# A change to a kernel

A Trainium2 kernel in raw Bass. Each change is traced through the code before it is run; then its result is given, and at the end why.

## The inputs

From the reference program:

~~~python
kernel_name = 'mk_gnn_resnorm_d2_gnn_r8_558a12'
~~~

The reference program's inputs, by name, type and shape:

~~~text
x: float32 [6250, 64]
src: int32 [200000]
dst: int32 [200000]
edge_type_50: int32 [200000]
L0_gnn_relation_emb: float32 [50, 64]
L0_gnn_fc_w: float32 [64, 128]
L0_gnn_fc_b: float32 [64]
L1_gnn_initial_weight: float32 [64, 64]
L1_gnn_w_ih: float32 [12288, 4096]
L1_gnn_w_hh: float32 [12288, 4096]
L1_gnn_b_ih: float32 [12288]
L1_gnn_b_hh: float32 [12288]
~~~

## The kernel

This version passes the check below. Parts that the changes do not touch are left out, as marked.

~~~python
from contextlib import ExitStack
import concourse.bass as bass
from concourse import mybir
ALU = mybir.AluOpType
ACT = mybir.ActivationFunctionType
AX = mybir.AxisListType.X
F32 = mybir.dt.float32
BF16 = mybir.dt.bfloat16
I32 = mybir.dt.int32
P = 128
NODES = 125
BIG = float(2.0 ** 100)
# ... lines 13 to 20 stand in the diff
    return bass.ds(start, n)
def loop(eng, lo, hi, step=1):
    return eng.bass.Fori(lo, hi, step, engines=(eng.engine,), hint_back_edge=True)
def wait(eng, sem, value):
    if isinstance(value, int) and value <= 0:
        return
    eng.wait_ge(sem, value)
def wait_tick(eng, tick, sem, value):
# ... lines 29 to 31 left out
    eng.sem_inc(tick, 1)
class Chain:
    def __init__(self, eng, sem, tick=None):
        self.eng, self.sem, self.tick, self.base, self.n = eng, sem, tick, 0, 0
    def __call__(self, ins):
        self.n += 1
        ins.then_inc(self.sem, 1)
        self.eng.wait_ge(self.sem, self.base + self.n)
    def mark(self, ins):
        self.n += 1
        ins.then_inc(self.sem, 1)
    def sync(self):
        self.eng.wait_ge(self.sem, self.base + self.n)
    def loop(self, hi, step, per, body):
        assert hi % step == 0
        before = self.base + self.n
        with loop(self.eng, 0, hi - step + 1, step) as i0:
            self.base, self.n = i0 * per + before, 0
            body(i0, step)
            self.eng.sem_inc(self.tick, 1)
            assert self.n == per * step, (self.n, per)
        self.base, self.n = before + hi * per, 0
def blocks_from(eng, table, i0, n, top, each):
    words = -(-n // each)
# ... lines 56 to 75 left out
    before = link.base + link.n if link else 0
# ... lines 77 to 82 left out
        link.base, link.n = (n - UNROLL) * PER_GROUP + before, 0
    steps(n, LAG, lambda u: tuple(u < lag for lag in LAGS))
PER_GROUP = 7
def gnn_kernel(nc, x, src, dst, typ, relT, fc_w, fc_b, w_ih, w_hh, h_col, h_mat, b_ih, b_hh, out):
    N, C = x.shape
    E = src.shape[0]
    R = relT.shape[1]
    NB = N // NODES
# ... lines 91 to 106 stand in the diff
    NGD = -(-(-(-E // GE)) // 8) * 8
    GP = NGD // 4
    GLAST = E // GE
    TD = NGD * KT
    W = 128
# ... lines 112 to 116 left out
    PIECES = ROUNDS * KC
    RING = 4
    BATCH = 8
    PA = 64
# ... lines 121 to 133 stand in the diff
    GW = 4
    GN = NG // 4
    TW = C + 1 + R
    MAX_NEAR = -(-NB // GW)
    NBW = MAX_NEAR * GW
    CHUNKS = T1 // P
# ... lines 140 to 146 stand in the diff
        def sb(name, shape, dt=F32):
# ... lines 148 to 155 stand in the diff
        lo_d = nc.dram_tensor("lo_d", (2, NG, GE), BF16).ap()
        list_lo_d = nc.dram_tensor("list_lo_d", (LC * P, P), BF16).ap()
        list_tab_d = nc.dram_tensor("list_tab_d", (2, LC * P), I32).ap()
        gate_d = nc.dram_tensor("gate_d", (2 * RC, 512), F32).ap()
        iota_f = sb("iota_f", [P, 832])
        iota_b = sb("iota_b", [P, 256], BF16)
        part_f = sb("part_f", [P, 1])
# ... lines 163 to 177 left out
        fcb = sb("fcb", [C, 1])
        rel = sb("rel", [C, R])
# ... lines 180 to 186 stand in the diff
        fc_ld = sem("fc_ld")
        piece_ld = [sem(f"piece_ld{i}") for i in range(RING)]
        PIECES_BEFORE, IDX_BEFORE = PIECES // RING * 16, 3 * 16
        scattered = [sem(f"scattered{h}") for h in range(2)]
        with ExitStack() as ph:
            def sb1(name, shape, dt=F32):
                return ph.enter_context(nc.sbuf_tensor(name, shape, dt))
# ... lines 194 to 197 left out
            iota_i = sb1("iota_i", [P, 832], I32)
            part_i = sb1("part_i", [P, 1], I32)
            tri = sb1("tri", [P, P])
            ones = sb1("ones", [P, P])
            idx_i = sb1("idx_i", [PS, 3, ES], I32)
            blk_i = sb1("blk_i", [PS, ES], I32)
# ... lines 204 to 223 stand in the diff
            end_group = sb1("end_group", [P, NB])
            gb = sb1("gb", [P, NG])
# ... lines 226 to 234 left out
            blank = sb1("blank", [P, P], I32)
            zero_row = sb1("zero_row", [P, W])
# ... lines 237 to 241 left out
            sign = both[:].rearrange("p a b -> p (a b)")[:, 0:4 * wide].rearrange("p (s w) -> p s w", s=4)
            place = both[:].rearrange("p a b -> p (a b)")[:, 4 * wide:5 * wide]
            assert 5 * wide <= 2 * 4 * GE
            lowest = sb1("lowest", [GP, 4])
# ... lines 246 to 252 stand in the diff
            sw_f = sb1("sw_f", [P, 1])
            deg = sb1("deg", [P, NB])
# ... lines 255 to 264 left out
            dv, blank_st, grp_set = map(sem1, ("dv", "blank_st", "grp_set"))
            cnt_rdy, pre_rdy, row_rdy, dst_up = map(sem1, ("cnt_rdy", "pre_rdy", "row_rdy", "dst_up"))
# ... lines 267 to 269 left out
            dtick1 = tick
            blk_rdy, side_rdy, run_rdy, sign_rdy, sign_used = map(
# ... lines 272 to 282 stand in the diff
                for i, v in enumerate((src, dst, typ)):
                    sp.dma_start(idx_i[:, i, :], v.rearrange("(p t) -> p t", p=PS)).then_inc(idx_ld, 16)
# ... lines 285 to 296 left out
                sp.wait_ge(const_rdy, 1)
                sp.dma_start(rec_d.rearrange("(a p) e -> p a e", p=P), blank[:].unsqueeze(1).broadcast_to([P, CHUNKS, P])
# ... lines 299 to 306 stand in the diff
                        n = min(GP, GLAST - c * GP)
                        sp.dma_start(t[0:n, c, :], v[c * GP * GE:(c * GP + n) * GE].rearrange("(p e) -> p e", e=GE)
                                     ).then_inc(grp_ld, 16)
                    n = E - GLAST * GE
                    sp.dma_start(t[GLAST - 3 * GP:GLAST - 3 * GP + 1, 3, 0:n],
                                 v[GLAST * GE:E].rearrange("(p e) -> p e", p=1)).then_inc(grp_ld, 16)
# ... lines 313 to 319 left out
            def _(pool):
                pool.iota(iota_i[:], pattern=[[1, 832]], base=0, channel_multiplier=0).then_inc(iota_rdy, 1)
                pool.iota(part_i[:], pattern=[[0, 1]], base=0, channel_multiplier=1).then_inc(iota_rdy, 1)
                pool.wait_ge(iota_rdy, 2)
                pool.memset(arena[96:P, 0:2 * SORT].bitcast(F32), FILL).then_inc(iota_rdy, 1)
                pool.wait_ge(iota_rdy, 3)
                pool.memset(sort_b[0:96, ES:SORT].bitcast(F32), FILL).then_inc(iota_rdy, 1)
                pool.wait_ge(iota_rdy, 4)
                pool.memset(grp_dst[:], PAD_DST).then_inc(grp_set, 1)
                pool.memset(grp_src[:], 0).then_inc(grp_set, 1)
# ... lines 330 to 346 stand in the diff
                act.activation(idx_i[:, 1, :], idx_i[:, 1, :], ACT.Copy, bias=float(DST_LEAD)).then_inc(dst_up, 1)
                act.wait_ge(blk_rdy, 1)
                for b in range(NB):
                    act.activation(junk_b[:], blk_b[:], ACT.Sign, bias=half_off[0:PS, b:b + 1],
                                   accum_out=sides[:, b:b + 1]).then_inc(side_rdy, 1)
# ... lines 352 to 362 left out
                evacuate(0)
                act.wait_ge(run_rdy, 1)
# ... lines 365 to 372 stand in the diff
                for s in range(2):
                    act.wait_ge(gate_st[s], ROUNDS // 2 * 64)
# ... lines 375 to 423 left out
            def _(dve):
# ... lines 425 to 434 left out
                block_of(blk_i[:], idx_i[:, 0, :])
                link(dve.tensor_copy(blk_b[:], blk_i[:]))
# ... lines 437 to 444 stand in the diff
                link(dve.scalar_tensor_tensor(out=idx_i[:, 2, :], in0=idx_i[:, 0, :], scalar=6, in1=idx_i[:, 2, :],
                                              op0=ALU.logical_shift_left, op1=ALU.bitwise_or))
# ... lines 447 to 452 left out
                link.mark(dve.tensor_scalar(ident_f[:], iota_f[:, 0:P], part_f[:], None, ALU.is_equal))
                link.mark(dve.tensor_scalar(tri[:], iota_f[:, 0:P], part_f[:], None, ALU.is_gt))
# ... lines 455 to 465 stand in the diff
                    while k:
                        one, two = (v[:, lo:lo + n].rearrange("p (a s k) -> p a s k", s=2, k=k) for v in (a, b))
# ... lines 468 to 478 left out
                    m *= 2
# ... lines 480 to 491 stand in the diff
                    m *= 2
# ... lines 493 to 502 left out
                link(dve.tensor_tensor_scan(end_group[:], ones[:, 0:NB], n_groups[:], 0.0, ALU.mult, ALU.add))
# ... lines 504 to 538 stand in the diff
                dve.sem_inc(grp_rdy, 1)
                link(dve.tensor_copy(grp_hi, grp_src[:]))
                dve.sem_inc(grp_rdy, 1)
# ... lines 542 to 554 left out
                link(dve.tensor_tensor(highest[:], highest[:], lowest[:], ALU.subtract))
# ... lines 556 to 562 stand in the diff
                                              op0=ALU.mult, op1=ALU.add))
# ... lines 564 to 572 left out
                    hots(s, s)
# ... lines 574 to 579 stand in the diff
                        link(dve.scalar_tensor_tensor(out=gb[:], in0=iota_f[:, 0:NG], scalar=end_group[:, ds(b0 + b, 1)],
# ... lines 581 to 610 left out
                def listed(b0, n):
                    for b in range(n):
                        end = end_tile[:, ds(b0 + b, 1)]
                        link.mark(dve.tensor_scalar(list_add[:, 0], list_no[:], end, n_tiles[:, ds(b0 + b, 1)],
                                                    ALU.is_ge, ALU.mult))
                        link.mark(dve.tensor_scalar(list_add[:, 1], list_no[:], end, left_up[:, ds(b0 + b, 1)],
                                                    ALU.is_ge, ALU.mult))
                        link(dve.scalar_tensor_tensor(out=list_b[:], in0=list_no[:], scalar=end, in1=list_b[:],
                                                      op0=ALU.is_ge, op1=ALU.add))
                        link.mark(dve.tensor_tensor(list_t[:], list_t[:], list_add[:, 0], ALU.add))
                        link(dve.tensor_tensor(list_left[:], list_left[:], list_add[:, 1], ALU.add))
# ... lines 622 to 650 left out
        NW = NG // 2 + 4
# ... lines 652 to 658 left out
        class Project:
# ... lines 660 to 697 left out
            def take(self, eng, take, i):
                lo, hi = cuts4[i]
                eng.wait_ge(self.made, i + 1)
                take(lo, hi, self.ps_a[:, i % 2, 0:hi - lo, 0:self.cols]).then_inc(self.taken, 1)
        class Tables:
# ... lines 703 to 711 left out
            def vector(self, dve, link):
                for half, (lo, hi) in enumerate(((0, half_cut), (half_cut, NB))):
                    dve.wait_ge(self.project.taken, len(cuts4) // 2 if half == 0 else len(cuts4))
                    a = self.a_all[:, lo:hi, 0:R]
                    dve.tensor_copy(tab[:, lo:hi, SC:SC + R], self.a_all[:, lo:hi, R:2 * R]).then_inc(self.tab_rdy, 1)
# ... lines 717 to 727 left out
            def sync(self, sp):
                for half, (lo, hi) in enumerate(((0, half_cut), (half_cut, NB))):
                    sp.wait_ge(self.tab_rdy, half + 1)
                    sp.dma_start(tab_d[self.hop][DST_LEAD + lo * NODES:DST_LEAD + hi * NODES].rearrange("(b p) w -> p b w", p=NODES),
                                 tab[0:NODES, lo:hi, :]
                                 ).then_inc(self.tab_st, 16)
                sp.wait_ge(self.tab_st, 32)
# ... lines 735 to 938 left out
        for hop in range(2):
            with ExitStack() as ph:
# ... lines 941 to 1091 left out
                with nc.Block() as block:
# ... lines 1093 to 1160 left out
                        def spread(g, p):
                            wait(pe, score_rdy, g + 1)
                            wait(pe, masked_rdy, g - 1)
                            for k in range(KT):
                                mm = pe.transpose(ps_s[:, p, k * P:(k + 1) * P],
                                                  score[:, p, k:k + 1].broadcast_to([P, P]), ident_f[:])
                            mm.then_inc(s_spread, 1)
# ... lines 1168 to 1238 left out
                    def _(dve):
# ... lines 1240 to 1244 left out
                        def body(i, u, stages, _):
# ... lines 1246 to 1291 left out
                            if stages[0]:
                                wait(dve, lo_in[u % 2], rows_in(i, u))
                                dve.sem_inc(dtick, 1)
                                with dve.bass.Fori(0, sweeps, 1, engines=(dve.engine,)) as t:
                                    dve.wait_ge(gathered, sweeps * i + (t + past))
                                    dve.tensor_scalar(hot_near[:, u % 2].rearrange("p b e -> p (b e)"), lo_wide[:, u % 8, 1, :],
                                                      node_code[:, ds(t, 1)], None, ALU.is_equal).then_inc(near_rdy, 1)
                            if stages[7]:
# ... lines 1300 to 1303 left out
                                dve.sem_inc(dtick, 1)
# ... lines 1305 to 1311 left out
                        dve.sem_inc(dtick, 1)
        with ExitStack() as ph:
# ... lines 1314 to 1358 left out
            with ExitStack() as st:
                x_rdy, parts_rdy, y_st, dvy = map(seml, ("x_rdy", "parts_rdy", "y_st", "dvy"))
                times_w = Project(st, "y", x0, weight, C, C, x_rdy)
                with nc.Block() as block:
                    @block.vector
                    def _(dve):
                        link = Chain(dve, dvy)
                        left = iter(range(len(cuts4)))
# ... lines 1367 to 1378 left out
                        for n, (lo, hi) in enumerate(halves):
# ... lines 1380 to 1383 left out
                            dve.sem_inc(x_rdy, 1)
# ... lines 1385 to 1425 left out
            lo_in = piece_ld[0:3]
            AHEAD = 5
            NP = NGD - JG
            LG = LT // KT
            pool_after = {q * (LT_IT // 2) // 8 - 1: q for q in range(1, 8)}
            with nc.Block() as block:
                @block.sync
                def _(sp):
                    sweeps = sp.value_load(n_sweeps[0:1, 0:1], min_val=1, max_val=NB // 2 + 1)
                    def list_rows(w, it, m):
                        n = w * LG + it * LG_IT + m
                        wait_tick(sp, tick, hot_rdy, n + 1)
                        sp.dma_start(list_lo[:, m % 3, :], list_lo_d.rearrange("(g k) e -> g (k e)", k=KT)[ds(it * LG_IT + m, 1), :]
                                     .broadcast_to([P, GE])).then_inc(lo_in[m % 3], 16)
                    with loop(sp, 0, sweeps) as w:
                        with loop(sp, 0, ITS) as it:
                            for h in range(2):
                                wait_tick(sp, tick, summed, w * NP + it * 8 + (h * 4 - 4 + AHEAD))
                                sp.dma_start(stage_idx[:, h, :], src_cols[:, ds(it * 8 + (JG + h * 4), 4), :]
# ... lines 1445 to 1452 stand in the diff
                                     x0[0:NODES, lo:hi, :]).then_inc(out_st, 16)
                    sp.wait_ge(out_st, 32)
                @block.gpsimd
                def _(pool):
                    sweeps = pool.value_load(n_sweeps[0:1, 0:1], min_val=1, max_val=NB // 2 + 1)
                    with loop(pool, 0, sweeps) as w:
                        with loop(pool, 0, ITS) as it:
                            for h in range(2):
                                f0 = w * NP + it * 8 + h * 4
                                wait_tick(pool, tick, summed, f0 - 3 + AHEAD)
                                wait_tick(pool, tick, staged[h], (w * ITS + it) * 16 + 16)
                                for g in range(4):
                                    if g:
                                        wait_tick(pool, tick, summed, f0 + g - 3 + AHEAD)
                                    for k in range(KT):
                                        j = g * KT + k
                                        pool.indirect_dma_start(
                                            out=rows[:, g, k].rearrange("p j c -> p (j c)"), out_offset=None, in_=y_d,
                                            in_offset=bass.IndirectOffsetOnAxis(ap=stage_idx[:, h, j:j + 1], axis=0)
                                        ).then_inc(landed[h * 4 + g], 16)
                @block.tensor
                def _(pe):
                    pe.sem_inc(summed, AHEAD)
                    pe.sem_inc(gathered, 6)
                    pe.sem_inc(spread_out, 4)
# ... lines 1478 to 1481 left out
                    def load(table, start, n, top):
                        _, v = pe.bass.values_load_multi_w_load_instructions(
                            table[0:1, ds(start, n)], engines=(pe.engine,), min_val=0, max_val=top,
                            skip_runtime_bounds_check_because="the table is held below the number of blocks")
                        return v
                    def gather(w, it, i, blocks):
                        f = w * (LT // 2) + it * (LT_IT // 2) + i
                        if i % 2 == 0:
                            pe.wait_ge(hot_rdy, w * LG + it * LG_IT + (i // 2 + 4))
                        pe.wait_ge(got_rdy, f + 1)
                        for j in range(2):
                            k = (2 * i + j) % KT
                            mm = pe.matmul(ps_got[:, j * 3 * C:(j + 1) * 3 * C],
                                           lhsT=from_node[:, i // 2 % 3, k * P:(k + 1) * P],
                                           rhs=y_parts[:, ds(blocks[k], 1)].rearrange("p b j c -> p (b j c)"),
                                           start=True, stop=True, skip_group_check=True)
                        mm.then_inc(gathered, 1)
                    def spread(w, it, i, slots):
                        f = w * (LT // 2) + it * (LT_IT // 2) + i
                        pe.wait_ge(got_rdy, f + 2)
                        for j in (2 * i, 2 * i + 1):
                            pe.wait_ge(win_rdy, w * LT + it * LT_IT + (j + 1))
                            for k in range(WIN):
                                for s in range(3):
                                    mm = pe.matmul(ps_total[:, ds(slots[j % KT] + k, 1), :].rearrange("p a c -> p (a c)"),
                                                   lhsT=to_node[:, j % 4, k * P:(k + 1) * P], rhs=got[:, j % 4, s, :],
                                                   start=False, stop=(s == 2), skip_group_check=True)
                            mm.then_inc(spread_out, 1)
                    def pool_group(w, it, q, slot):
                        f, u = w * NP + it * 8 + q, q % 4
                        pe.wait_ge(landed[q], (w * ITS + it) * 64 + 64)
                        pe.wait_ge(near_rdy, f + 1)
                        for j in range(2):
                            for k in range(KT):
                                for s in range(3):
                                    mm = pe.matmul(ps_total[:, ds(slot + j, 1), :].rearrange("p a c -> p (a c)"),
# ... lines 1518 to 1544 stand in the diff
                    dve.sem_inc(hot_rdy, 3)
                    dve.sem_inc(tab_new, 1)
# ... lines 1547 to 1553 stand in the diff
                    def to_nodes(w, it, j):
                        dve.wait_ge(spread_out, w * LT + it * LT_IT + (j + 1))
                        dve.tensor_scalar(to_node[:, j % 4, :], wins_list[:],
                                          list_rel.rearrange("p c t -> p (c t)")[:, ds(it * LT_IT + j, 1)], None, ALU.is_equal
                                          ).then_inc(win_rdy, 1)
# ... lines 1559 to 1564 left out
                    with loop(dve, 0, sweeps) as w:
                        with loop(dve, 0, ITS) as it:
                            from_nodes(w, it, 0)
                            windows(w, it, 0)
                            for j in range(LT_IT):
                                if j % KT == 1 and j // KT + 1 < LG_IT:
                                    from_nodes(w, it, j // KT + 1)
# ... lines 1572 to 1582 stand in the diff
                        link.n = 0
# ... lines 1584 to 1593 left out
                        dve.sem_inc(tab_new, 1)
                        dve.sem_inc(tick, 1)
                    link.base, link.n = sweeps * 9, 0
                    link(dve.tensor_tensor(y[:, 0:WIN - 1], y[:, 0:WIN - 1], ps_total[:, NB:SLOTS, :], ALU.add))
                    for n, (lo, hi) in enumerate(halves):
# ... lines 1599 to 1606 left out
                        dve.sem_inc(fin_rdy, 1)
                @block.scalar
                def _(act):
# ... lines 1610 to 1625 stand in the diff
    import numpy as np
# ... lines 1627 to 1647 left out
~~~

## The check

Each version is built for the chip and then run in the instruction-level simulator with its race detector on. The run must end, and the outputs must be finite and agree with the reference within bounds. A version can fail by a data race, a semaphore race, a deadlock, NaN or inf, wrong values, a read of memory that it has not written, or a refusal by the build. The simulator fills memory that was never written with NaN and refuses most reads of bytes that still belong to an earlier tile.

## Change 1, to the kernel above

~~~diff
--- before.py
+++ after.py
@@ -13,8 +13,8 @@
 NO_SCORE = -float(2.0 ** 97)
 PAD_DST = 30000
 PAD_LO = 127
-DST_LEAD = 1024
-FILL = 2.0 ** 122
+DST_LEAD = 1
+FILL = 2.0 ** 113
 KT = 4
 GE = KT * P
 def ds(start, n):
@@ -91,16 +91,19 @@
     assert NB * NODES == N and NODES <= P and NB % 10 == 0 and NB <= 62
     PS = 125
     ES = E // PS
-    assert PS * ES == E and (ES + NB) % 2 == 0
-    PAIRS = (ES + NB) // 2
+    assert PS * ES == E
     SORT = 2048
     BODY = ES // 512 * 512
-    TAIL = 128
-    assert ES + NB <= BODY + TAIL <= SORT and R <= 63 and N + DST_LEAD < 2 ** 13
-    UP = 31
+    TAIL = 256
+    assert ES + 3 * NB <= BODY + TAIL <= SORT and R <= 63 and N + DST_LEAD < 2 ** 13 - 1
+    UP = 25
     DOWN = NB - UP
-    CUTS = (0, 192, PAIRS)
-    NG0 = -(-(E + PS * NB + NB * (GE - 2)) // GE)
+    assert UP <= 28 and DOWN <= 28
+    QUADS = -(-(ES + 3 * NB) // 4)
+    CUTS = (0, 192, QUADS)
+    PLACES = QUADS + 2 * NB
+    SPARE = 4 * QUADS + 3 * NB
+    NG0 = -(-(E + NB * (GE - 1)) // GE)
     NG = -(-NG0 // 32) * 32
     T1 = NG * KT
     MIN_ROUNDS = -(-(-(-E // GE)) // UNROLL)
@@ -121,13 +124,12 @@
     JG = PA * ES // GE
     assert JG * GE == PA * ES and JG % 8 == 0
     ITS = (NGD - JG) // 8
-    LISTED = (PA * (ES + NB) + NB * (P - 2)) // P + 1
+    LISTED = (PA * ES + NB * (P - 1)) // P + 1
     LG_IT = 9
     LT_IT = LG_IT * KT
-    LT_TAIL = 12
-    LT = LT_IT * ITS + LT_TAIL
+    LT = LT_IT * ITS
     LC = -(-LT // P)
-    assert LISTED <= LT and LG_IT % 3 == 0 and LT_IT % 12 == 0 and LT_TAIL % 12 == 0
+    assert LISTED <= LT and LG_IT % 3 == 0 and LT_IT % 12 == 0
     WIN = 3
     SLOTS = NB + WIN - 1
     B_DST = 30000
@@ -140,7 +142,7 @@
     assert CHUNKS * P == T1 and GN <= P
     ARENA = 7 * 2 * GE
     BLANK = DST_LEAD << 13 | PAD_LO << 6 | 63
-    PAIR_ROWS = (T1 + 1) * P // 2
+    WORDS = (T1 + 1) * P
     LIST_COLS = LC * P
     NW = NG // 2 + 4
     with ExitStack() as ctx:
@@ -148,8 +150,8 @@
             return ctx.enter_context(nc.sbuf_tensor(name, shape, dt))
         def sem(name):
             return ctx.enter_context(nc.semaphore(name))
-        rec_all = nc.dram_tensor("rec_d", (PAIR_ROWS + P * PAIRS, 2), I32).ap()
-        rec_tile = rec_all[0:PAIR_ROWS].rearrange("(t e) f -> t (e f)", f=2, e=P // 2)
+        rec_all = nc.dram_tensor("rec_d", (WORDS + P * SPARE, 1), I32).ap()
+        rec_tile = rec_all[0:WORDS].rearrange("(t e) f -> t (e f)", e=P)
         rec_d = rec_tile[0:T1]
         tab_d = [nc.dram_tensor(f"tab{h}_d", (DST_LEAD + N, W), F32).ap() for h in range(2)]
         y_d = nc.dram_tensor("y_d", (N, 3 * C), BF16).ap()
@@ -180,7 +182,7 @@
         const_rdy = sem("const_rdy")
         landed_y = [sem(f"landed_y{i}") for i in range(8)]
         arena = sb("arena", [P, ARENA], I32)
-        row_all = sb("row_all", [P, max(PAIRS, LIST_COLS + 3 * NW)], I32)
+        row_all = sb("row_all", [P, max(PLACES, LIST_COLS + 3 * NW)], I32)
         tick = sem("tick")
         sort_staged = [sem(f"staged{h}") for h in range(2)]
         idx_ld = sem("idx_ld")
@@ -204,20 +206,24 @@
             blk_b = sb1("blk_b", [PS, ES], BF16)
             junk_b = sb1("junk_b", [PS, ES], BF16)
             counts = sb1("counts", [P, NB])
-            count_i = sb1("count_i", [PS, NB], I32)
-            odd_i = sb1("odd_i", [PS, NB], I32)
+            count_i = sb1("count_i", [P, NB], I32)
+            left_i = sb1("left_i", [P, NB], I32)
+            need_i = sb1("need_i", [P, NB], I32)
+            need_pad = sb1("need_pad", [P, 3, NB], I32)
             pad_word = sb1("pad_word", [P, NB], I32)
-            pairs = sb1("pairs", [P, NB])
+            pad_low = sb1("pad_low", [P, NB], I32)
             half_off = sb1("half_off", [P, NB])
             sides = sb1("sides", [PS, NB + 1])
             base = sb1("base", [P, NB])
-            run = sb1("run", [P, NB + 1])
-            run_base = sb1("run_base", [P, NB + 1])
-            run_end = sb1("run_end", [P, NB + 1])
-            run_at = sb1("run_at", [P, NB + 1])
-            run_off = sb1("run_off", [P, NB + 1])
-            run_step = sb1("run_step", [P, NB])
+            quads = sb1("quads", [P, NB])
+            left = sb1("left", [P, NB])
+            run_n, run_left, run_quads, run_base, run, run_end, run_at, run_off, run_step, run_rest, rest_at, one_at = (
+                sb1(f"run_{i}", [P, NB]) for i in range(12))
+            rest_off = sb1("rest_off", [P, 2, NB], I32)
             run_mid = sb1("run_mid", [P, 1])
+            spare_at = sb1("spare_at", [P, 1])
+            rest_two = sb1("rest_two", [P, NB, 2])
+            rest_one = sb1("rest_one", [P, NB])
             tot = sb1("tot", [P, NB])
             n_groups_i = sb1("n_groups_i", [P, NB], I32)
             n_groups = sb1("n_groups", [P, NB])
@@ -246,7 +252,6 @@
             highest = sb1("highest", [GP, 4])
             span = sb1("span", [GP, 1])
             dst_t = sb1("dst_t", [P, NGD, KT])
-            dst_ti = sb1("dst_ti", [P, NGD, KT], I32)
             lo_t = sb1("lo_t", [P, TD], BF16)
             hi_t = sb1("hi_t", [P, TD], BF16)
             win_f = sb1("win_f", [P, NGD])
@@ -272,11 +277,17 @@
                 sem1, ("blk_rdy", "side_rdy", "run_rdy", "sign_rdy", "sign_used"))
             hot_rdy, hot_used = sem1("hot_rdy"), sem1("hot_used")
             sort_a, sort_b = arena[:, 0:SORT], arena[:, SORT:2 * SORT]
+            code_i = arena[0:PS, 2 * SORT:2 * SORT + ES]
+            spare_row = arena[:, 2 * SORT + ES:2 * SORT + ES + PLACES]
+            no_quad, field, picked_j = (arena[:, 2 * SORT + i * QUADS:2 * SORT + (i + 1) * QUADS] for i in range(3))
+            picked_j = picked_j.bitcast(F32)
+            dst_ti = sort_b[:, 0:TD]
+            assert 3 * QUADS <= ES and 2 * SORT + ES + PLACES <= ARENA and TD <= SORT
             batches = TD // BATCH
             assert batches * BATCH == TD and batches % 2 == 0
             TURN_AT, LIM_AT, COUNT_AT = 2 * KC + KC // 2, 4 * KC, 3 * KC + 4
             assert COUNT_AT + batches < PIECES
-            run_order = [DOWN] + [k for k in range(1, NB + 1) if k != DOWN]
+            run_order = [DOWN] + [k for k in range(1, NB) if k != DOWN]
             block = ph.enter_context(nc.Block())
             @block.sync
             def _(sp):
@@ -299,8 +310,7 @@
                              ).then_inc(blank_st, 16)
                 sp.dma_start(rec_tile[T1:T1 + 1], blank[0:1, :]).then_inc(blank_st, 16)
                 for h in range(2):
-                    sp.dma_start(tab_d[h][0:DST_LEAD].rearrange("(a p) w -> p a w", p=P),
-                                 zero_row[:].unsqueeze(1).broadcast_to([P, DST_LEAD // P, W])).then_inc(blank_st, 16)
+                    sp.dma_start(tab_d[h][0:DST_LEAD], zero_row[0:DST_LEAD, :]).then_inc(blank_st, 16)
                 sp.wait_ge(grp_set, 2)
                 for v, t in ((dst, grp_dst), (src, grp_src)):
                     for c in range(4):
@@ -330,17 +340,24 @@
                 pool.wait_ge(grp_set, 2)
                 pool.memset(x0[96:P], 0.0).then_inc(x_ld, 1)
                 pool.wait_ge(blank_st, 64)
+                def scatter(j, words):
+                    h = j // 16 % 2
+                    if j % 16 == 0:
+                        wait(pool, scattered[h], j // 32 * 256)
+                    pool.indirect_dma_start(
+                        out=rec_all, out_offset=bass.IndirectOffsetOnAxis(ap=row_all[:, j:j + 1], axis=0),
+                        in_=words, in_offset=None).then_inc(scattered[h], 16)
                 for c in range(len(CUTS) - 1):
                     pool.wait_ge(row_rdy, c + 1)
                     for j in range(CUTS[c], CUTS[c + 1]):
-                        h = j // 16 % 2
-                        if j % 16 == 0:
-                            wait(pool, scattered[h], j // 32 * 256)
-                        pool.indirect_dma_start(
-                            out=rec_all, out_offset=bass.IndirectOffsetOnAxis(ap=row_all[:, j:j + 1], axis=0),
-                            in_=sort_a[:, 2 * j:2 * j + 2], in_offset=None).then_inc(scattered[h], 16)
+                        scatter(j, sort_a[:, 4 * j:4 * j + 4])
+                pool.wait_ge(row_rdy, len(CUTS))
+                for k in range(NB):
+                    scatter(QUADS + k, rest_two[:, k, :].bitcast(I32))
+                for k in range(NB):
+                    scatter(QUADS + NB + k, rest_one[:, k:k + 1].bitcast(I32))
                 for h in range(2):
-                    pool.wait_ge(scattered[h], len([j for j in range(PAIRS) if j // 16 % 2 == h]) * 16)
+                    pool.wait_ge(scattered[h], len([j for j in range(PLACES) if j // 16 % 2 == h]) * 16)
             @block.scalar
             def _(act):
                 act.wait_ge(idx_ld, 48)
@@ -365,8 +382,8 @@
                 for c in range(len(CUTS) - 1):
                     w = CUTS[c + 1] - CUTS[c]
                     for i, k in enumerate(run_order):
-                        wait(act, sign_used, c * NB + i - 3)
-                        act.activation(sign[:, (c * NB + i) % 4, 0:w], iota_f[:, CUTS[c]:CUTS[c + 1]], ACT.Sign,
+                        wait(act, sign_used, c * len(run_order) + i - 3)
+                        act.activation(sign[:, (c * len(run_order) + i) % 4, 0:w], iota_f[:, CUTS[c]:CUTS[c + 1]], ACT.Sign,
                                        bias=run_at[:, k:k + 1]).then_inc(sign_rdy, 1)
                 for r in range(1, ROUNDS):
                     evacuate(r)
@@ -437,8 +454,8 @@
                 dve.sem_inc(blk_rdy, 1)
                 link.mark(dve.scalar_tensor_tensor(out=idx_i[:, 0, :], in0=blk_i[:], scalar=-float(NODES), in1=idx_i[:, 0, :],
                                                    op0=ALU.mult, op1=ALU.add))
-                link(dve.scalar_tensor_tensor(out=blk_i[:], in0=blk_i[:], scalar=UP - 0.5, in1=blk_i[:],
-                                              op0=ALU.is_gt, op1=ALU.add))
+                link(dve.tensor_scalar(code_i, blk_i[:], UP - 0.5, float(31 - UP), ALU.is_gt, ALU.mult))
+                link(dve.scalar_tensor_tensor(out=blk_i[:], in0=code_i, scalar=1.0, in1=blk_i[:], op0=ALU.add, op1=ALU.add))
                 dve.wait_ge(dst_up, 1)
                 link.mark(dve.scalar_tensor_tensor(out=blk_i[:], in0=blk_i[:], scalar=2.0 ** 13, in1=idx_i[:, 1, :],
                                                    op0=ALU.mult, op1=ALU.add))
@@ -455,11 +472,20 @@
                 link.mark(dve.memset(counts[:], 0.0))
                 link.mark(dve.memset(blank[:], BLANK))
                 link.mark(dve.memset(zero_row[:], 0.0))
-                link(dve.scalar_tensor_tensor(out=pad_word[:], in0=iota_i[:, 0:NB], scalar=UP - 0.5, in1=iota_i[:, 0:NB],
-                                              op0=ALU.is_gt, op1=ALU.add))
+                link.mark(dve.memset(pad_low[:, 0:UP], 2 ** 13 - 1))
+                link.mark(dve.memset(pad_low[:, UP:NB], 0))
+                link.mark(dve.tensor_scalar(pad_word[:, 0:UP], iota_i[:, 0:UP], 2.0 ** 13, 2.0 ** 13 + 2 ** 13 - 1, ALU.mult, ALU.add))
+                link.mark(dve.tensor_scalar(pad_word[:, UP:NB], iota_i[:, UP:NB], 2.0 ** 13, (32 - UP) * 2.0 ** 13, ALU.mult, ALU.add))
+                link.sync()
                 dve.sem_inc(const_rdy, 1)
-                link(dve.scalar_tensor_tensor(out=pad_word[:], in0=pad_word[:], scalar=26, in1=blank[:, 0:NB],
-                                              op0=ALU.logical_shift_left, op1=ALU.bitwise_or))
+                link.mark(dve.scalar_tensor_tensor(out=pad_word[:], in0=pad_word[:], scalar=13, in1=pad_low[:],
+                                                   op0=ALU.logical_shift_left, op1=ALU.bitwise_or))
+                link(dve.tensor_scalar(spare_at[:], part_f[:], float(SPARE), float(WORDS), ALU.mult, ALU.add))
+                link.mark(dve.tensor_scalar(spare_row[:, 0:QUADS], iota_f[:, 0:QUADS], 4.0, spare_at[:], ALU.mult, ALU.add))
+                link(dve.tensor_scalar(spare_at[:], spare_at[:], 4.0 * QUADS, None, ALU.add))
+                link.mark(dve.tensor_scalar(spare_row[:, QUADS:QUADS + NB], iota_f[:, 0:NB], 2.0, spare_at[:], ALU.mult, ALU.add))
+                link(dve.tensor_scalar(spare_at[:], spare_at[:], 2.0 * NB, None, ALU.add))
+                link(dve.tensor_scalar(spare_row[:, QUADS + NB:PLACES], iota_f[:, 0:NB], spare_at[:], None, ALU.add))
                 def merge(a, b, lo, n, m):
                     a, b = a.bitcast(F32), b.bitcast(F32)
                     k = m // 2
@@ -480,12 +506,19 @@
                 dve.wait_ge(side_rdy, NB)
                 link(dve.tensor_tensor(counts[0:PS], sides[:, 0:NB], sides[:, 1:NB + 1], ALU.subtract))
                 link(dve.tensor_scalar(counts[0:PS], counts[0:PS], 0.5, None, ALU.mult))
-                link(dve.tensor_copy(count_i[:], counts[0:PS]))
-                link(dve.tensor_scalar(odd_i[:], count_i[:], 1, None, ALU.bitwise_and))
-                link.mark(dve.copy_predicated(sort_b[0:PS, ES:ES + NB], odd_i[:], pad_word[0:PS]))
-                link(dve.tensor_tensor(counts[0:PS], counts[0:PS], odd_i[:], ALU.add))
                 dve.sem_inc(cnt_rdy, 1)
-                link.mark(dve.tensor_scalar(pairs[:], counts[:], 0.5, None, ALU.mult))
+                link(dve.tensor_copy(count_i[:], counts[:]))
+                link.mark(dve.tensor_scalar(left_i[:], count_i[:], 3, None, ALU.bitwise_and))
+                link(dve.tensor_scalar(need_i[:], count_i[:], -1.0, None, ALU.mult))
+                link.mark(dve.tensor_scalar(count_i[:], count_i[:], 2, None, ALU.logical_shift_right))
+                link(dve.tensor_scalar(need_i[:], need_i[:], 3, None, ALU.bitwise_and))
+                for k in range(3):
+                    link.mark(dve.tensor_scalar(need_pad[:, k, :], need_i[:], float(k), None, ALU.is_gt))
+                link.mark(dve.tensor_copy(quads[:], count_i[:]))
+                link.mark(dve.tensor_copy(left[:], left_i[:]))
+                link.sync()
+                for k in range(3):
+                    link.mark(dve.copy_predicated(sort_b[0:PS, ES + k * NB:ES + (k + 1) * NB], need_pad[0:PS, k, :], pad_word[0:PS]))
                 ta, tb, m = sort_b, sort_a, 2
                 while m <= TAIL:
                     ta, tb = merge(ta, tb, BODY, TAIL, m)
@@ -504,35 +537,45 @@
                 link(dve.tensor_tensor(base[:], end_group[:], n_groups[:], ALU.subtract))
                 link(dve.scalar_tensor_tensor(out=base[:], in0=base[:], scalar=float(GE), in1=ps_small[:, 0, 0:NB],
                                               op0=ALU.mult, op1=ALU.add))
-                for to, v, one in ((run, pairs, 1.0), (run_base, base, 0.5)):
-                    link.mark(dve.tensor_scalar(to[:, 0:DOWN], v[:, UP:NB][:, ::-1], one, None, ALU.mult))
-                    link.mark(dve.tensor_scalar(to[:, DOWN:NB], v[:, 0:UP], one, None, ALU.mult))
-                    link.mark(dve.memset(to[:, NB:NB + 1], 0.0))
+                for to, v in ((run_n, counts), (run_left, left), (run_quads, quads), (run_base, base)):
+                    link.mark(dve.tensor_copy(to[:, 0:DOWN], v[:, UP:NB][:, ::-1]))
+                    link.mark(dve.tensor_copy(to[:, DOWN:NB], v[:, 0:UP]))
                 link.sync()
-                link(dve.tensor_tensor_scan(run_end[:], ones[:, 0:NB + 1], run[:], 0.0, ALU.mult, ALU.add))
+                link(dve.scalar_tensor_tensor(out=run[:], in0=run_left[:], scalar=0.0, in1=run_quads[:], op0=ALU.is_gt, op1=ALU.add))
+                link(dve.tensor_tensor_scan(run_end[:], ones[:, 0:NB], run[:], 0.0, ALU.mult, ALU.add))
                 link(dve.tensor_tensor(run_at[:], run[:], run_end[:], ALU.subtract))
-                link.mark(dve.scalar_tensor_tensor(out=run_off[:, 0:DOWN], in0=run_end[:, 0:DOWN], scalar=-1.0,
-                                                   in1=run_base[:, 0:DOWN], op0=ALU.add, op1=ALU.add))
-                link.mark(dve.tensor_tensor(run_off[:, DOWN:NB], run_base[:, DOWN:NB], run_at[:, DOWN:NB], ALU.add))
-                link(dve.tensor_scalar(run_off[:, NB:NB + 1], part_f[:], float(PAIRS), float(PAIR_ROWS), ALU.mult, ALU.add))
+                link.mark(dve.scalar_tensor_tensor(out=run_off[:], in0=run_at[:], scalar=4.0, in1=run_base[:], op0=ALU.mult, op1=ALU.add))
+                link(dve.tensor_tensor(run_rest[:], run_quads[:], run_at[:], ALU.subtract))
+                link(dve.scalar_tensor_tensor(out=run_off[:, 0:DOWN], in0=run_at[:, 0:DOWN], scalar=-4.0, in1=run_base[:, 0:DOWN],
+                                              op0=ALU.mult, op1=ALU.add))
+                link(dve.scalar_tensor_tensor(out=run_off[:, 0:DOWN], in0=run_off[:, 0:DOWN], scalar=-4.0, in1=run_n[:, 0:DOWN],
+                                              op0=ALU.add, op1=ALU.add))
                 link.mark(dve.tensor_scalar(run_at[:], run_at[:], 0.5, None, ALU.add))
-                link.mark(dve.tensor_tensor(run_mid[:], run_off[:, 0:1], run_off[:, NB:NB + 1], ALU.add))
-                link(dve.tensor_tensor(run_step[:], run_off[:, 1:NB + 1], run_off[:, 0:NB], ALU.subtract))
+                link.mark(dve.tensor_tensor(run_mid[:], run_off[:, 0:1], run_off[:, NB - 1:NB], ALU.add))
+                link(dve.tensor_tensor(run_step[:, 1:NB], run_off[:, 1:NB], run_off[:, 0:NB - 1], ALU.subtract))
                 link.mark(dve.tensor_scalar(run_mid[:], run_mid[:], 0.5, None, ALU.mult))
-                link(dve.tensor_scalar(run_step[:], run_step[:], 0.5, None, ALU.mult))
+                link(dve.tensor_scalar(run_step[:, 1:NB], run_step[:, 1:NB], 0.5, None, ALU.mult))
                 dve.sem_inc(run_rdy, 1)
+                quad_words = sort_a[:, 0:4 * QUADS].rearrange("p (j w) -> p j w", w=4)
+                link(dve.tensor_scalar(field, quad_words[:, :, 3], 13, 2 ** 13 - 1, ALU.logical_shift_right, ALU.bitwise_and))
+                link(dve.scalar_tensor_tensor(out=field, in0=field, scalar=-(2.0 ** 13 - 1), in1=field,
+                                              op0=ALU.add, op1=ALU.mult))
+                link(dve.tensor_scalar(no_quad, field, 0.0, None, ALU.is_equal))
                 for c in range(len(CUTS) - 1):
-                    w = CUTS[c + 1] - CUTS[c]
+                    t = slice(CUTS[c], CUTS[c + 1])
+                    w = t.stop - t.start
                     to = place[:, 0:w]
                     for i, k in enumerate(run_order):
-                        n = c * NB + i
+                        n = c * len(run_order) + i
                         dve.wait_ge(sign_rdy, n + 1)
                         if i == 0:
-                            link(dve.tensor_tensor(to, sign[:, n % 4, 0:w], iota_f[:, CUTS[c]:CUTS[c + 1]], ALU.mult))
-                        dve.scalar_tensor_tensor(out=to, in0=sign[:, n % 4, 0:w], scalar=run_step[:, k - 1:k], in1=to,
+                            link(dve.scalar_tensor_tensor(out=to, in0=sign[:, n % 4, 0:w], scalar=4.0, in1=iota_f[:, t],
+                                                          op0=ALU.mult, op1=ALU.mult))
+                        dve.scalar_tensor_tensor(out=to, in0=sign[:, n % 4, 0:w], scalar=run_step[:, k:k + 1], in1=to,
                                                  op0=ALU.mult, op1=ALU.add).then_inc(sign_used, 1)
                         dve.wait_ge(sign_used, n + 1)
-                    link(dve.tensor_scalar(row_all[:, CUTS[c]:CUTS[c + 1]], to, run_mid[:], None, ALU.add))
+                    link(dve.tensor_scalar(row_all[:, t], to, run_mid[:], None, ALU.add))
+                    link(dve.copy_predicated(row_all[:, t], no_quad[:, t], spare_row[:, t]))
                     dve.sem_inc(row_rdy, 1)
                 dve.wait_ge(grp_ld, 160)
                 link(dve.tensor_copy(grp_f, grp_dst[:]))
@@ -556,7 +599,7 @@
                 link(dve.tensor_reduce(span[:], highest[:], AX, ALU.max))
                 dve.sem_inc(lim_rdy, 1)
                 dst_n = dst_t[:].rearrange("p g k -> p (g k)")
-                dst_b = dst_ti[:].rearrange("p g k -> p (g k)")
+                dst_b = dst_ti
                 block_of(dst_b, dst_n)
                 link.mark(dve.tensor_copy(hi_t[:], dst_b))
                 link(dve.scalar_tensor_tensor(out=lo_t[:], in0=dst_b, scalar=-float(NODES), in1=dst_n,
@@ -574,6 +617,28 @@
                 with loop(dve, 2, batches - 1, 2) as i0:
                     for s in range(2):
                         hots(i0 + s, s)
+                for k in range(NB):
+                    for w in range(3):
+                        link.mark(dve.scalar_tensor_tensor(
+                            out=picked_j, in0=iota_f[:, 0:QUADS], scalar=run_rest[:, k:k + 1],
+                            in1=quad_words[:, :, w].bitcast(F32), op0=ALU.is_equal, op1=ALU.mult,
+                            accum_out=rest_two[:, k, w:w + 1] if w < 2 else rest_one[:, k:k + 1]))
+                        link.sync()
+                link.mark(dve.tensor_copy(rest_at[:], run_base[:]))
+                link(dve.tensor_scalar(left_i[:], run_left[:], 1.0, None, ALU.is_equal))
+                link.mark(dve.copy_predicated(rest_one[:].bitcast(I32), left_i[:], rest_two[:, :, 0].bitcast(I32)))
+                link(dve.scalar_tensor_tensor(out=rest_at[:, DOWN:NB], in0=run_quads[:, DOWN:NB], scalar=4.0,
+                                              in1=run_base[:, DOWN:NB], op0=ALU.mult, op1=ALU.add))
+                link.mark(dve.scalar_tensor_tensor(out=one_at[:], in0=run_left[:], scalar=-1.0, in1=rest_at[:],
+                                                   op0=ALU.add, op1=ALU.add))
+                link.mark(dve.tensor_copy(row_all[:, QUADS:QUADS + NB], rest_at[:]))
+                link.mark(dve.tensor_scalar(rest_off[:, 0, :], run_left[:], 2.0, None, ALU.is_lt))
+                link(dve.tensor_copy(need_i[:], run_left[:]))
+                link.mark(dve.tensor_copy(row_all[:, QUADS + NB:PLACES], one_at[:]))
+                link(dve.tensor_scalar(need_i[:], need_i[:], 1, None, ALU.bitwise_and))
+                link(dve.tensor_scalar(rest_off[:, 1, :], need_i[:], 0.0, None, ALU.is_equal))
+                link(dve.copy_predicated(row_all[:, QUADS:PLACES], rest_off[:].rearrange("p v k -> p (v k)"), spare_row[:, QUADS:PLACES]))
+                dve.sem_inc(row_rdy, 1)
                 link(dve.memset(gb[:], 0.0))
                 def group(b0, n):
                     for b in range(n):
@@ -1445,8 +1510,6 @@
                                              .rearrange("p g k -> p (g k)")).then_inc(staged[h], 16)
                                 for m in range(5) if h == 0 else range(5, LG_IT):
                                     list_rows(w, it, m)
-                        for m in range(LT_TAIL // KT):
-                            list_rows(w, ITS, m)
                     for n, (lo, hi) in enumerate(halves):
                         sp.wait_ge(fin_rdy, n + 1)
                         sp.dma_start(out[lo * NODES:hi * NODES].rearrange("(b p) c -> p b c", p=NODES),
@@ -1518,27 +1581,23 @@
                                                    lhsT=near[:, u % 2, k, j * P:(j + 1) * P], rhs=rows[:, u, k, s, :],
                                                    start=False, stop=(s == 2), skip_group_check=True)
                         mm.then_inc(summed, 1)
-                    def listed(w, it, tiles, pool_slot):
-                        blocks = load(list_tab[:, 0], it * LT_IT, KT, NB - 1)
-                        gather(w, it, 0, blocks)
-                        if pool_slot:
-                            pool_group(w, it, 0, pool_slot[0])
-                        for i in range(tiles // 2):
-                            if i % 2 == 0:
-                                slots = load(list_tab[:, 1], it * LT_IT + 2 * i, KT, NB - 1)
-                            if i + 1 < tiles // 2:
-                                if (i + 1) % 2 == 0:
-                                    blocks = load(list_tab[:, 0], it * LT_IT + 2 * (i + 1), KT, NB - 1)
-                                gather(w, it, i + 1, blocks)
-                            spread(w, it, i, slots)
-                            if pool_slot and i in pool_after:
-                                pool_group(w, it, pool_after[i], pool_slot[pool_after[i]])
                     with loop(pe, 0, sweeps) as w:
                         wait_tick(pe, tick, tab_new, w + 1)
                         with loop(pe, 0, ITS) as it:
                             pool_slot = load(window0, it * 8 + JG, 8, NB - 1)
-                            listed(w, it, LT_IT, pool_slot)
-                        listed(w, ITS, LT_TAIL, None)
+                            blocks = load(list_tab[:, 0], it * LT_IT, KT, NB - 1)
+                            gather(w, it, 0, blocks)
+                            pool_group(w, it, 0, pool_slot[0])
+                            for i in range(LT_IT // 2):
+                                if i % 2 == 0:
+                                    slots = load(list_tab[:, 1], it * LT_IT + 2 * i, KT, NB - 1)
+                                if i + 1 < LT_IT // 2:
+                                    if (i + 1) % 2 == 0:
+                                        blocks = load(list_tab[:, 0], it * LT_IT + 2 * (i + 1), KT, NB - 1)
+                                    gather(w, it, i + 1, blocks)
+                                spread(w, it, i, slots)
+                                if i in pool_after:
+                                    pool_group(w, it, pool_after[i], pool_slot[pool_after[i]])
                 @block.vector
                 def _(dve):
                     link = Chain(dve, dvl)
@@ -1547,7 +1606,7 @@
                     sweeps = dve.value_load(n_sweeps[0:1, 0:1], min_val=1, max_val=NB // 2 + 1)
                     def from_nodes(w, it, m):
                         n = w * LG + it * LG_IT + m
-                        dve.wait_ge(lo_in[m % 3], w * (LG // 3 * 16) + it * (LG_IT // 3 * 16) + (m // 3 * 16 + 16 + PIECES_BEFORE))
+                        dve.wait_ge(lo_in[m % 3], (w * ITS + it) * (LG_IT // 3 * 16) + (m // 3 * 16 + 16 + PIECES_BEFORE))
                         dve.wait_ge(gathered, n * 2 + 2)
                         dve.tensor_scalar(from_node[:, m % 3, :], list_lo[:, m % 3, :], part_f[:], None, ALU.is_equal
                                           ).then_inc(hot_rdy, 1)
@@ -1572,11 +1631,6 @@
                                 to_nodes(w, it, j)
                                 if j % 2 and j // 2 in pool_after:
                                     windows(w, it, pool_after[j // 2])
-                        from_nodes(w, ITS, 0)
-                        for j in range(LT_TAIL):
-                            if j % KT == 1 and j // KT + 1 < LT_TAIL // KT:
-                                from_nodes(w, ITS, j // KT + 1)
-                            to_nodes(w, ITS, j)
                         dve.wait_ge(spread_out, w * LT + (LT + 4))
                         dve.wait_ge(summed, w * NP + (NP + AHEAD))
                         link.base = w * 9
@@ -1610,16 +1664,13 @@
                     act.sem_inc(got_rdy, 1)
                     sweeps = act.value_load(n_sweeps[0:1, 0:1], min_val=1, max_val=NB // 2 + 1)
                     with loop(act, 0, sweeps) as w:
-                        def take(it, tiles):
-                            for i in range(tiles // 2):
+                        with loop(act, 0, ITS) as it:
+                            for i in range(LT_IT // 2):
                                 f = w * (LT // 2) + it * (LT_IT // 2) + i
                                 act.wait_ge(gathered, f + 7)
                                 act.wait_ge(spread_out, f * 2 + 2)
                                 act.activation(got[:, 2 * (i % 2):2 * (i % 2) + 2].rearrange("p b j c -> p (b j c)"), ps_got,
                                                ACT.Copy).then_inc(got_rdy, 1)
-                        with loop(act, 0, ITS) as it:
-                            take(it, LT_IT)
-                        take(ITS, LT_TAIL)
                     for n, (lo, hi) in enumerate(halves):
                         root(act, 3 + n, lo, hi)
 def kernel(**inputs):
~~~

### Trace

**Step 1. The hunks in order.**
- Constants: `DST_LEAD` 1024→1, `FILL` 2^122→2^113.
- Shapes: pairs become quads, with `TAIL` 256, `UP` 25, `PLACES`, `SPARE`, and smaller `NG0`, `LISTED` and `LT`.
- `rec_all` becomes one word wide, and `row_all` is resized.
- New phase-1 tiles appear; `dst_ti` moves into `sort_b`; `code_i`, `spare_row`, `no_quad`, `field` and `picked_j` take arena columns.
- Zero rows of `tab_d` shrink. The pool scatters four, two or one words.
- ACT and DVE sign loops run NB-1 runs.
- DVE gets new keys, pads, counts, run offsets, `no_quad` and leftover picking.
- The last phase loses its `LT_TAIL` loops on SP, PE, DVE and ACT.

**Step 2. Sizes.** The asserts fit NB=50, ES=1600, E=200000. The old `LISTED` was (64·1650+6300)//128+1 = 875 ≤ 876. The new one is (102400+6350)//128+1 = 850 ≤ LT = 36·24 = 864. QUADS = ceil(1750/4) = 438 and PLACES = 538. SPARE = 1752+150 = 1902. NG0 = 441, so NG = 448, T1 = 1792 and CHUNKS = 14, exactly. ES+3·NB = 1750 ≤ 1536+256. The arena needs 4096+1600+538 = 6234 ≤ 7168. 3·438 = 1314 ≤ 1600, and TD = 1568 ≤ 2048. The removed `dst_ti` frees 6272 bytes, more than the small tiles add. All asserts hold.

**Step 3. Key encoding.** Blocks 0..24 get codes 1..25. Block 25 gets 25+6+1 = 32 and block 49 gets 56. The largest key before the shift is 56·8192+6250, below 2^24, so it is exact. As fp32, an all-ones exponent needs code 31 or 63, and neither occurs, so no NaN. FILL is 0x78000000, code 30, above every key, with field 0.
Does code 32 make subnormals? Yes: block 25 with a shifted dst below 1024 has exponent 0, which the old lead avoided. Minimum, maximum and multiplication by 1.0 keep such values unless they are flushed. The Trainium skill reports no flush for this path; it stays a risk.

**Step 4. Pads.** Codes up to 25 take dst field 8191, so they sort last in their run. Upper codes take field 0, the smallest magnitude among the negatives, and also sort last, because real dst is at least 1. Block 25's pad is -0.0, and no +0.0 key exists. `need_i` = (-count)&3, and three predicated copies place 0..3 pads in columns 1600..1749. A partial quad therefore always has a pad as word 3. The test `(field - 8191) * field == 0` catches both pads and FILL; products stay under 2^24 in magnitude.

**Step 5. Sort buffers.** Does one more tail stage flip the buffer? If each pass of `merge` swaps buffers, stages 2..128 take 28 passes and 2..256 take 36, both even. The tail ends in `sort_b`, where columns 1792..2047 still hold FILL. The body's passes are unchanged. The merge's return is left out, but `while k:` supports this count.

**Step 6. Counts.** `left_i` and `need_i` read `count_i`; the linked `need_i` waits for both before the shift overwrites it. Rows 125..127 of `counts` are zero from the memset. `cnt_rdy` now follows the final value of `counts`, and nothing printed changes it later.

**Step 7. Offsets.** `run_at` = -start, and `run_rest` = start+quads, the partial quad's index. For an upper block, row(j) = base+n-4+4·start-4j: the first quad lands at base+n-4 and the last full one at base+left. The rest fills base..base+left-1. For lower blocks row(j) = base+4(j-start), with the rest at base+4·quads. The sign at run DOWN turns the slope from -4 to +4. Steps k=1..49 telescope from `run_off[0]`, with `run_mid` the average of first and last. `run_step[:,0]` is never written, and `run_order` never reads k=0. The ±0.5 keeps Sign off zero.

**Step 8. Sign handshake.** ACT waits `c*49+i-3`, DVE waits `n+1` with n=c·49+i. At c=1, i=0 ACT waits 46 and DVE waits 50. Four slots match; at c=1, i=48, n=97 and both counts reach 98.

**Step 9. Leftovers.** Each pick multiplies a 0/1 mask by a finite word, so the sum is exactly that word. `link.sync()` separates reuses of `picked_j`. Left=1 uses word 0 through `rest_one`; left=2 uses the pair; left=3 uses the pair plus word 2 at rest_at+2. `rest_off` sends the others to spare rows. With left=0 the picked value is meaningless but goes to spare.

**Step 10. Scatter.** Could the first chunks read rows being rewritten? DVE later writes `row_all` only from column 438, and `row_rdy` reaches 3 only after those writes are linked. Picking only reads `sort_a`. The wait at j=32 is 256, matching sixteen transfers of 16. The final counts cover 538 places. Indices stay below 229504+243456 = 472960, exact in fp32 and in bounds. Spare quads, pairs and singles are disjoint, so no destination repeats. The pool waits for DVE past `hots`, and no printed wait of `hots` needs a scatter.
The destination row is one word while `in_` is four. Whether the builder takes the length from `in_` is unknown; the Trainium skill does not say.

**Step 11. Arena aliases.** `spare_row` begins at 2·SORT+ES, past the later masks, which end at 2·SORT+1314. `code_i` is consumed before `no_quad` exists. `dst_ti` overwrites `sort_b` after the sort has left its result in `sort_a`. Other phase-1 uses of these arena columns are left out.

**Step 12. Table rows.** One zero row is a `[1, W]` copy. Four blank transfers still give `blank_st` = 64. BLANK names dst 1, node 0, with lo 127 as before.

**Step 13. Last phase.** Each iteration loads nine list rows, three per ring slot. `(w*ITS+it)*48` plus 16..48 matches `lo_in`. LT = 864 is used alike in `spread_out` and `win_rdy`, and as LT//2 in `got_rdy`; DVE's end wait of w·LT+LT+4 includes PE's initial 4. The tail was removed on all four engines, so no wait lacks its increment.
`scattered` outlives the phase and its final totals changed; any later use is left out.

**Step 14. Weighing.** No printed line yields a fault. The riskiest new access is the four-word scatter at one-word row offsets. Its disjointness is closed by the `no_quad` predicated copy into `row_all`, and its order by `pool.wait_ge(row_rdy, c + 1)`. Residual doubts are the builder's treatment of unequal row widths, subnormal keys, and hidden arena or semaphore reuse. The forecast is a pass; wrong values would be the next likeliest result.

Verdict before the run: it passes the check (chance of passing: 75 in 100).

### Result

The version passed the check. It also gave the right result on a Trainium2 chip.

## Why change 1 passed

A near version failed with a data race:

~~~text
RaceCondition: Single-core race (core 0)
WRITE(run_7) without proper synchronization with prior op WRITE(run_7) which is DVE instruction #270, but this WRITE is only synchronized with DVE instructions through #269.
Prior Instruction I-7107 : DVE TensorScalarPtr wait:S[dv]>=269 out=[dt.float32@run_7_set:[[50, 128], [1, 50]]] in=[dt.float32@run_6_set:[[50, 128], [1, 50]], 4, dt.float32@run_3_set:[[50, 128], [1, 50]]] op0=AluOpType.mult reverse0=False op1=AluOpType.add reverse1=False apply_transpose=False is_tensor_scalar_addr=False is_scalar_tensor_tensor=True is_tensor_tensor_scan=False negate_second_output=False  update:S[dv]++1
[cut]
~~~

From that version to this one:

~~~diff
--- before.py
+++ after.py
@@ -546,5 +546,5 @@
                 link(dve.tensor_tensor(run_at[:], run[:], run_end[:], ALU.subtract))
                 link.mark(dve.scalar_tensor_tensor(out=run_off[:], in0=run_at[:], scalar=4.0, in1=run_base[:], op0=ALU.mult, op1=ALU.add))
-                link.mark(dve.tensor_tensor(run_rest[:], run_quads[:], run_at[:], ALU.subtract))
+                link(dve.tensor_tensor(run_rest[:], run_quads[:], run_at[:], ALU.subtract))
                 link(dve.scalar_tensor_tensor(out=run_off[:, 0:DOWN], in0=run_at[:, 0:DOWN], scalar=-4.0, in1=run_base[:, 0:DOWN],
                                               op0=ALU.mult, op1=ALU.add))
~~~

The place that the near version broke is the double write of `run_off`, allocated as `run_7`. The first instruction fills all 50 columns with 4·`run_at` + `run_base`. The next `scalar_tensor_tensor` rewrites `run_off[:, 0:DOWN]`, 25 of those columns. Only `run_rest` stands between them.

In the passing version that line is `link(dve.tensor_tensor(run_rest[:], ...))`. `Chain.__call__` then waits for `base + n`, so the counter must include the marked `run_off` increment and that of `run_rest`. The overwrite starts after the first write has completed.

In the near version the line was `link.mark`, which increments without waiting. The message agrees: the prior write waits for `S[dv]>=269`, is DVE instruction #270, and the second write is synchronized only through #269. The message names the earlier instruction in full and the later one only as a write of `run_7`; the next write in the code is the `0:DOWN` rewrite.

The deciding rule is the checker's, taken from the message: the vector engine's program order does not order two overlapping writes. The vector engine page supports it only for a read after a write, where its DRAIN is no visibility fence; it does not measure write after write. No chip run of the near version is shown.

The trace in hindsight. Step 7 recomputes the offsets correctly, but it treats the two writes of `run_off` as arithmetic and never asks what orders them, so the line that the near version broke was not closed. Steps 3, 4, 7, 9 and 10 do close the value risks of keys, pads, rows and spare places. The pass and the chip result settle, for the inputs run, the subnormal keys of step 3 and the four-word scatter of step 10. Step 5 rested on the left-out merge return and step 11 on left-out arena uses; the pass shows no harm from them.

To carry over. When a change to a raw Vector engine sequence writes a whole tile and then rewrites part of it, count the increments between the two writes and find the wait that covers the first, since a `link.mark` supplies none.
